# A change to a kernel

A Trainium2 kernel in raw Bass. Each change is traced through the code before it is run; then its result is given, and at the end why.

## The inputs

The reference program's inputs, by name, type and shape:

~~~text
x: float32 [64, 64, 256]
cond_256: float32 [64, 64]
L0_cond_norm_w: float32 [256, 64]
L0_cond_up_w: float32 [2048, 256]
L0_cond_down_w: float32 [256, 1024]
L1_cond_attn_gamma_w: float32 [256, 64]
L1_cond_attn_beta_w: float32 [256, 64]
L1_cond_W_q: float32 [256, 256]
L1_cond_W_k: float32 [256, 256]
L1_cond_W_v: float32 [256, 256]
L1_cond_W_o: float32 [256, 256]
L1_cond_attn_alpha_w: float32 [256, 64]
L1_cond_ffn_gamma_w: float32 [256, 64]
L1_cond_ffn_beta_w: float32 [256, 64]
L1_cond_gate_w: float32 [1024, 256]
L1_cond_hidden_w: float32 [1024, 256]
L1_cond_out_w: float32 [256, 1024]
L1_cond_out_b: float32 [256]
L1_cond_ffn_alpha_w: float32 [256, 64]
L2_cond_Wd: float32 [128, 256]
L2_cond_bd: float32 [128]
L2_cond_Wu: float32 [256, 128]
L2_cond_bu: float32 [256]
L2_cond_Wdd: float32 [32768, 64]
L2_cond_bdd: float32 [32768]
L2_cond_Wdu: float32 [32768, 64]
L2_cond_bdu: float32 [32768]
L3_cond_weight: float32 [256]
L3_cond_bias: float32 [256]
L3_cond_lin_w: float32 [256, 64]
L3_cond_lin_b: float32 [256]
~~~

## The kernel

This version passes the check below. Parts that the changes do not touch are left out, as marked.

~~~python
from contextlib import ExitStack
import numpy as np
import concourse.bass as bass
from concourse import mybir
F32 = mybir.dt.float32
F32R = mybir.dt.float32r
BF16 = mybir.dt.bfloat16
ALU = mybir.AluOpType
ACT = mybir.ActivationFunctionType
AX = mybir.AxisListType
P = 128
B, L, D = 64, 64, 256
TOKENS = B * L
HALVES = D // P
CB = 8
T = CB * L
CHUNKS = TOKENS // T
# ... lines 18 to 34 left out
def build(nc, xT, condT, condW, vecs, mask, genW, upT, downT, qkvoT, ffT, outT, out):
    ctx = ExitStack()
    with ctx:
        def sb(stack, name, shape, dt=F32):
            return stack.enter_context(nc.sbuf_tensor(name, shape, dt))
        def sem(name):
            return ctx.enter_context(nc.semaphore(name))
# ... lines 42 to 54 left out
        parity = sb(ctx, "parity", [P, 2])
        raw_a = sb(ctx, "raw_a", [P, 2 * 2048])
# ... lines 57 to 70 left out
        def setup():
            w = ExitStack()
            with w:
# ... lines 74 to 89 left out
                with nc.Block() as block:
                    @block.sync
                    def _(sp):
                        for dst, src in ((cT[0:COND], condT), (cT[COND:P], condT), (cW[:], condW), (vec[:], vecs), (parity[:], mask)):
                            sp.dma_start(dst, src).then_inc(small_in, 16)
                        sp.dma_start(x[:, :, 0:T], xTh[:, :, 0:T]).then_inc(x_in[0], 16)
                        sp.dma_start(raw_a[:].rearrange("p (k n) -> p k n", k=2), upT).then_inc(raw_ready, 16)
                        for h in range(2):
                            for j in range(2):
                                sp.dma_start(cin[h * GSTAGES:(h + 1) * GSTAGES, j], genW[GK - 1 - j, :, h]).then_inc(base_in, 16)
                        sp.dma_start(x[:, :, T:2 * T], xTh[:, :, T:2 * T]).then_inc(x_in[1], 16)
                        sp.dma_start(raw_b[:].rearrange("p (k n) -> p k n", k=8), downT).then_inc(down_in, 16)
                        for c in range(2, CHUNKS):
                            sp.dma_start(x[:, :, span(c, T)], xTh[:, :, span(c, T)]).then_inc(x_in[2], 16)
                        sp.wait_ge(c_ready, 6)
# ... lines 105 to 107 left out
                        sp.wait_ge(base_sent, 32)
# ... lines 109 to 125 left out
                    def _(dve):
                        nc.vector.memset(hsd[:], 0.0).then_inc(hs_ready, 1)
                        nc.vector.memset(ones[:], 1.0).then_inc(set_dve, 1)
                        nc.vector.memset(mean1[:], 1.0 / D).then_inc(set_dve, 1)
# ... lines 130 to 134 left out
                        for h in range(2):
                            at = slice(h * COND, (h + 1) * COND)
                            nc.vector.tensor_scalar(hsd[at, at], cT[at], 0.1, None, ALU.mult).then_inc(hs_ready, 1)
# ... lines 138 to 143 left out
                        nc.vector.tensor_tensor(w2[:], vec[:, WEIGHT, :], vec[:, WEIGHT, :], ALU.mult).then_inc(cv_dve, 1)
                        for h in range(HALVES):
                            nc.vector.tensor_scalar(cv[:, SHIFT3, h], cv[:, SHIFT3, h], vec[:, BIAS, h:h + 1],
                                                    vec[:, WEIGHT, h:h + 1], ALU.add, ALU.mult).then_inc(cv_dve, 1)
# ... lines 148 to 159 left out
                        nc.vector.scalar_tensor_tensor(out=cs[:], in0=cin[:, 1], scalar=0.1, in1=cin[:, 0],
                                                       op0=ALU.mult, op1=ALU.add).then_inc(c_ready, 1)
                        for i in range(3):
                            dve.wait_ge(c_ready, 2 * i + 1)
                            nc.vector.tensor_copy(c3[:, i], cs[:]).then_inc(c_ready, 1)
                            if i < 2:
                                dve.wait_ge(c_ready, 2 * i + 2)
                                nc.vector.tensor_tensor(cs[:], cs[:], c3[:, i], ALU.subtract).then_inc(c_ready, 1)
                        norm0.dve_lo(dve, 0, 0)
                    @block.scalar
                    def _(act):
# ... lines 171 to 181 left out
                        split_weights(act, None, raw_a[:], up_hi, up_lo, by_tile, uph_ready, upl_ready)
# ... lines 183 to 200 left out
        class InverseRoot:
            def __init__(self, s, name, eps, ms, ms_ready, used, shared=None):
                self.eps, self.ms, self.ms_ready, self.used = eps, ms, ms_ready, used
                self.base = 0
                if shared is not None:
# ... lines 206 to 217 left out
            def act_read(self, act, c, first=False):
# ... lines 219 to 222 left out
                nc.scalar.activation(self.mse[:], self.ms, ACT.Identity, bias=self.eps[:, 1:2], scale=0.5).then_inc(self.y0_ready, 1)
            def act_root(self, act, c):
                at = self.base + c
                act.wait_ge(self.y0_ready, at * 3 + 1)
                nc.scalar.activation(self.y0[:], self.mse[:], ACT.Abs_reciprocal_sqrt, scale=2.0).then_inc(self.y0_ready, 1)
                act.wait_ge(self.y0_ready, at * 3 + 2)
                nc.scalar.activation(self.y15[:], self.y0[:], ACT.Copy, scale=1.5).then_inc(self.y0_ready, 1)
            def pool_newton(self, pool, c, first=False):
                at = self.base + c
                pool.wait_ge(self.y0_ready, at * 3 + 3)
                nc.gpsimd.tensor_tensor(self.nt[:], self.mse[:], self.y0[:], ALU.mult).then_inc(self.newton, 1)
                for step in (1, 2):
                    pool.wait_ge(self.newton, at * 4 + step)
                    nc.gpsimd.tensor_tensor(self.nt[:], self.nt[:], self.y0[:], ALU.mult).then_inc(self.newton, 1)
# ... lines 237 to 239 left out
                nc.gpsimd.tensor_tensor(self.rinv[:], self.y15[:], self.nt[:], ALU.subtract).then_inc(self.newton, 1)
        class Norm(InverseRoot):
            def __init__(self, s, name, gamma, beta, ms_bank, shared=None, base=0, n_base=0):
                self.gamma, self.beta = gamma, beta
                self.xr_ready = sem(name + "_xr_ready") if shared is None else shared.xr_ready
                ms_ready = sem(name + "_ms_ready") if shared is None else shared.ms_ready
                InverseRoot.__init__(self, s, name, eps6, ms_bank, ms_ready, self.xr_ready, shared)
                self.base, self.n_base = base, n_base
                if shared is not None:
                    self.sq, self.sqs, self.n, self.hi, self.lo = shared.sq, shared.sqs, shared.n, shared.hi, shared.lo
# ... lines 250 to 255 left out
                self.hi = sb(s, name + "_hi", [P, 2, HALVES, T], F32R)
                self.lo = sb(s, name + "_lo", [P, 2, HALVES, T], F32R)
# ... lines 258 to 262 left out
            def next_layer(self, gamma, beta, ms_bank):
                return Norm(ctx, "norm", gamma, beta, ms_bank, self, self.base + CHUNKS, self.normed(CHUNKS - 1))
# ... lines 265 to 280 left out
            def dve_scale(self, dve, c, first=False):
# ... lines 282 to 285 left out
                nc.vector.tensor_tensor(self.n[:], x[:, :, span(c, T)], over_second(self.rinv[:], HALVES),
                                        ALU.mult).then_inc(self.xr_ready, 1)
            def pool_gamma(self, pool, c):
                pool.wait_ge(self.xr_ready, self.base + c + 1)
                n4 = self.n[:].rearrange("p h (b t) -> p h b t", b=CB)
                nc.gpsimd.tensor_tensor(n4, n4, over_tokens(cv[:, self.gamma, :, span(c, CB)]), ALU.mult).then_inc(self.n_ready, 1)
                if self.beta is not None:
                    pool.wait_ge(self.n_ready, self.n_base + c * 2 + 1)
                    nc.gpsimd.tensor_tensor(n4, n4, over_tokens(cv[:, self.beta, :, span(c, CB)]), ALU.add).then_inc(self.n_ready, 1)
            def normed(self, c):
                return self.n_base + (c + 1) * (1 if self.beta is None else 2)
            def act_hi(self, act, c, par):
                act.wait_ge(self.n_ready, self.normed(c))
                nc.scalar.activation(self.hi[:, par], self.n[:], ACT.Copy).then_inc(self.hi_ready, 1)
            def pool_lo(self, pool, c, par):
                pool.wait_ge(self.hi_ready, self.base + c + 1)
                nc.gpsimd.tensor_tensor(self.lo[:, par], self.n[:], self.hi[:, par].bitcast(F32),
                                        ALU.subtract).then_inc(self.lo_ready, 1)
            def dve_lo(self, dve, c, par):
                dve.wait_ge(self.hi_ready, self.base + c + 1)
                nc.vector.tensor_tensor(self.lo[:, par], self.n[:], self.hi[:, par].bitcast(F32),
                                        ALU.subtract).then_inc(self.lo_ready, 1)
            def pe_ready(self, pe, c):
                pe.wait_ge(self.lo_ready, self.base + c + 1)
        def product(out_, w_hi, w_lo, hi, lo, start, stop):
            nc.tensor.matmul(out_, w_hi, hi, start=start, stop=False)
            nc.tensor.matmul(out_, w_hi, lo, start=False, stop=False)
            return nc.tensor.matmul(out_, w_lo, hi, start=False, stop=stop)
        def split_weights(act, dve, raw, hi, lo, columns, hi_sem, lo_sem, before=0):
            for i, first in enumerate(columns):
                at, to, where = slice(first, first + 512), first // 2048, slice(first % 2048, first % 2048 + 512)
                if act is not None:
                    nc.scalar.activation(hi[to][:, where], raw[:, at], ACT.Copy).then_inc(hi_sem, 1)
# ... lines 319 to 324 stand in the diff
        norm_f = norm_a.next_layer(GAMMA_F, BETA_F, bank[4])
        k0_hi = sb(ctx, "k0_hi", [P, 2048], F32R)
        k0_lo = sb(ctx, "k0_lo", [P, 2048], F32R)
        wh_ready, wl_ready = sem("a_wh"), sem("a_wl")
        layer0_weights = ExitStack()
        up_hi = (k0_hi, sb(layer0_weights, "up_hi", [P, 2048], F32R))
        up_lo = (k0_lo, sb(layer0_weights, "up_lo", [P, 2048], F32R))
        tern = sb(layer0_weights, "tern", [P, 8, D], BF16)
# ... lines 333 to 337 left out
        def layer0():
            s = ExitStack()
            with s:
# ... lines 341 to 379 left out
                def early(c, n):
                    return isinstance(c, int) and c < n
                def norm_of(c):
                    return (early_a, c - CHUNKS) if isinstance(c, int) and c >= CHUNKS else (norm0, c)
                with nc.Block() as block:
                    @block.sync
                    def _(sp):
                        sp.dma_start(raw_a[:, 0:2048].rearrange("p (k n) -> p k n", k=2), qkvoT).then_inc(raw_ready, 16)
                        gen_base = base3.rearrange("h i n -> (h i) n")
                        def load(s, par, first):
                            if not first:
                                sp.wait_ge(gen_psum, s * 2 - 2)
                            for h in range(2):
                                sp.dma_start(gin[h * COND:(h + 1) * COND, par], genW[0:COND, s, h]).then_inc(gin_ready[par], 16)
                            sp.dma_start(gb[:, par], gen_base[:, span(s, GCOLS)]).then_inc(gin_ready[par], 16)
                        def send(s, par):
                            sp.wait_ge(gen_act, s * 2 + 2)
                            sp.dma_start(scratch[:, s], gout[:, par]).then_inc(gout_sent[par], 16)
                        load(0, 0, True)
                        load(1, 1, True)
                        with sp.Fori(1, GSTAGES // 2, 1) as i:
# ... lines 401 to 405 left out
                        sp.wait_ge(raw_ready, 32)
# ... lines 407 to 419 left out
                    def _(act):
# ... lines 421 to 425 left out
                        def generated(c, m):
# ... lines 427 to 433 left out
                            nc.scalar.activation(gout[:, m // 2 % 2, m % 2 * 512:(m % 2 + 1) * 512], bank[5], ACT.Copy).then_inc(gen_act, 1)
                        def it(c, par, what):
# ... lines 436 to 442 stand in the diff
                                if m == 0 and not early(c, 2):
                                    generated(c - 1, 7)
# ... lines 445 to 449 left out
                                if m == (4 if "c" in what else 2) and "p" in what:
# ... lines 451 to 454 left out
                                    nc.scalar.activation(r_sb[:], bank[6], ACT.Copy).then_inc(rs_ready, 1)
                                    nc.scalar.activation(s_sb[:], bank[7], ACT.Copy).then_inc(rs_ready, 1)
# ... lines 457 to 459 left out
                                if m == 5 and "r" in what:
                                    if early(c, 1):
                                        act.wait_ge(x_in[2], 16 * (CHUNKS - 2))
# ... lines 463 to 470 left out
                    def _(dve):
                        def gated(c, par, m):
                            dve.wait_ge(val_ready, c * 8 + m + 1)
                            dve.wait_ge(g_ready, c * 8 + m + 1)
                            nc.vector.tensor_tensor(h[:, par, m], bank[2 * (m % 2) + 1][:], g[:, m % 2], ALU.mult).then_inc(h_ready, 1)
                        def quantize_weights(n):
                            if n == 0:
                                dve.wait_ge(wmean, 1)
                                nc.vector.tensor_scalar(wscale[:, 1:2], bank[5][:, 0:1], 1.0 / FF, 1e-5, ALU.mult, ALU.max).then_inc(wq, 1)
                                dve.wait_ge(wq, 1)
                                nc.vector.reciprocal(wscale[:, 2:3], wscale[:, 1:2]).then_inc(wq, 1)
                                nc.vector.tensor_scalar(wscale[:, 3:4], wscale[:, 1:2], 1.0 / 127.0, None, ALU.mult).then_inc(wq, 1)
                            if n == 1:
                                dve.wait_ge(wq, 3)
                                nc.vector.tensor_scalar(wround, raw_b[:], wscale[:, 2:3], ROUND, ALU.mult, ALU.add).then_inc(wq, 1)
# ... lines 486 to 497 left out
                        def token_scales(c):
# ... lines 499 to 508 left out
                            for i in range(4):
                                nc.vector.tensor_scalar(diag[:, 1, i], ident[:], tok[:, 1, i:i + 1], wscale[:, 3:4],
                                                        ALU.mult, ALU.mult).then_inc(diag_ready, 1)
                            dve.wait_ge(tok_ready, c * 3 + 3)
                            for i in range(4):
                                nc.vector.tensor_scalar(diag[:, 0, i], ident[:], tok[:, 2, i:i + 1], 127.0,
                                                        ALU.mult, ALU.mult).then_inc(diag_ready, 1)
                        def quantize(c, par, i):
                            m2 = slice(2 * i, 2 * i + 2)
# ... lines 518 to 521 left out
                            nc.vector.tensor_tensor(h[:, par, m2], h[:, par, m2], over_second(r_sb[:], 2),
                                                    ALU.mult).then_inc(hr_ready, 1)
                            dve.wait_ge(hr_ready, c * 4 + i + 1)
                            nc.vector.tensor_scalar(q[:, m2], h[:, par, m2], ROUND, -ROUND, ALU.add, ALU.add).then_inc(q_ready, 1)
                        def leave(c):
                            for t in range(HALVES):
                                dve.wait_ge(y_ready, c * 2 + t + 1)
                                nc.vector.tensor_tensor(ys[:, t], bank[6 + t], s_sb[:], ALU.mult).then_inc(ysc_ready, 1)
                                dve.wait_ge(ysc_ready, c * 2 + t + 1)
                                xs = x[:, t, span(c, T)]
                                nc.vector.tensor_tensor(xs, xs, ys[:, t], ALU.add).then_inc(y_done, 1)
                        def it(c, par, what):
# ... lines 534 to 540 stand in the diff
                                if "c" in what:
                                    if m == 0 and "y" in what:
                                        dve.wait_ge(q_ready, c * 4 - 4)
# ... lines 544 to 561 left out
                    def _(pe):
                        def hidden(c, par, m):
# ... lines 564 to 567 left out
                            for off, done, to in ((FF, gate_ready, bank[2 * (m % 2)]), (0, val_ready, bank[2 * (m % 2) + 1])):
                                at = slice(off + m * P, off + (m + 1) * P)
                                for k in range(HALVES):
                                    mm = product(to[:], up_hi[k][:, at], up_lo[k][:, at], norm0.hi[:, par, k],
                                                 norm0.lo[:, par, k], k == 0, k == 1)
                                mm.then_inc(done, 1)
                        def generate(c, m):
                            s_par, half = m // 2 % 2, slice(m % 2 * 512, (m % 2 + 1) * 512)
# ... lines 576 to 624 left out
        def attention():
            s = ExitStack()
            with s:
                early_f = norm_f.by_bank(norm_a.ms)
# ... lines 629 to 637 stand in the diff
                rsm = sb(s, "rsm", [P, 2, 32])
                pT = sb(s, "pT", [P, 2, 2, 4, P], BF16)
                o_hi = sb(s, "o_hi", [P, HALVES, T], F32R)
                o_lo = sb(s, "o_lo", [P, HALVES, T], F32R)
                yt = sb(s, "yt", [P, HALVES, T])
                obank = bank[0]
                def pbank(c, i):
                    return bank[1 + i % 3] if early(c, 1) else bank[1]
# ... lines 646 to 653 stand in the diff
                t_ready, t_hi, t_lo = sem("a_t"), sem("a_thi"), sem("a_tlo")
                o_ready, oh_ready, ol_ready = sem("a_o"), sem("a_oh"), sem("a_ol")
                y_ready, ysc_ready, y_done = sem("a_y"), sem("a_ysc"), sem("a_ydone")
# ... lines 657 to 666 left out
                def norm_of(c):
                    return (early_f, c - CHUNKS) if isinstance(c, int) and c >= CHUNKS else (norm_a, c)
                def early(c, n):
                    return isinstance(c, int) and c < n
                with nc.Block() as block:
                    @block.sync
                    def _(sp):
                        sp.dma_start(raw_a[:].rearrange("p (k n) -> p k n", k=2), ffT).then_inc(raw_ready, 16)
# ... lines 675 to 689 stand in the diff
                            nc.gpsimd.tensor_tensor(pv, pv, over_tokens(rsm[:, half]), ALU.mult).then_inc(snorm, 1)
                        def add_output(c, t):
                            pool.wait_ge(ysc_ready, c * 2 + t + 1)
                            xs = x[:, t, span(c, T)]
                            nc.gpsimd.tensor_tensor(xs, xs, yt[:, t], ALU.add).then_inc(y_done, 1)
                        def it(c, par, what):
# ... lines 696 to 706 left out
                            if "n" in what:
                                n, k = norm_of(c + 2)
                                n.pool_newton(pool, k)
                                n, k = norm_of(c + 2)
# ... lines 711 to 719 stand in the diff
                        def q_part(c, par, t):
                            act.wait_ge(proj, c * 6 + t + 1)
# ... lines 722 to 743 stand in the diff
                            act.wait_ge(ssub, c * 4 + half * 2 + j + 1)
                            at = slice(j * 1024, (j + 1) * 1024)
                            nc.scalar.activation(pr[:, half, at], pr[:, half, at], ACT.Exp).then_inc(sexp, 1)
                        def turned(c, half, i):
                            n = c * 8 + half * 4 + i
                            act.wait_ge(t_ready, n + 1)
                            if not (early(c, 1) and half * 4 + i < 2):
                                act.wait_ge(o_ready, n - 1)
                            nc.scalar.activation(pT[:, 0, i % 2].rearrange("p g n -> p (g n)"), bank[2 + i % 2][:],
                                                 ACT.Copy).then_inc(t_hi, 1)
                        def o_part(c, half):
                            act.wait_ge(o_ready, c * 8 + half * 4 + 4)
                            if not early(c, 1):
                                act.wait_ge(y_ready, c * 2)
                            nc.scalar.activation(o_hi[:, :, half * 256:(half + 1) * 256],
                                                 obank[:].rearrange("p (t n) -> p t n", t=2), ACT.Copy).then_inc(oh_ready, 1)
# ... lines 760 to 769 stand in the diff
                            if "l" in what:
                                n, k = norm_of(c + 1)
                                n.act_hi(act, k, 1 - par)
# ... lines 773 to 791 left out
                                q_part(c + 1, 1 - par, 1)
                            if "p" in what:
                                o_part(c - 1, 0)
# ... lines 795 to 819 stand in the diff
                    @block.vector
                    def _(dve):
                        def q_part(c, par, t):
                            dve.wait_ge(q_hi, c * 2 + t + 1)
# ... lines 824 to 852 stand in the diff
                                                    score[:, 2 * j:2 * j + 2].rearrange("p g (u k) -> p (g u) k", k=L), AX.X,
                                                    ALU.max).then_inc(smax, 1)
                        def shift(c, half, j):
# ... lines 856 to 858 left out
                            nc.vector.tensor_tensor(pr[:, half, j * 1024:(j + 1) * 1024].rearrange("p (u k) -> p u k", k=L),
                                                    score[:, 2 * j:2 * j + 2].rearrange("p g (u k) -> p (g u) k", k=L),
                                                    over_tokens(mxs[:, half, j * 16:(j + 1) * 16]), ALU.subtract).then_inc(ssub, 1)
                        def sums(c, half, j):
                            dve.wait_ge(sexp, c * 4 + half * 2 + j + 1)
                            nc.vector.tensor_reduce(sm[:, half, j * 16:(j + 1) * 16],
                                                    pr[:, half, j * 1024:(j + 1) * 1024].rearrange("p (u k) -> p u k", k=L), AX.X,
# ... lines 866 to 869 left out
                        def turned(c, half, i):
                            dve.wait_ge(t_hi, c * 8 + half * 4 + i + 1)
                            nc.vector.tensor_tensor(pT[:, 1, i % 2].rearrange("p g n -> p (g n)"), bank[2 + i % 2][:],
                                                    pT[:, 0, i % 2].rearrange("p g n -> p (g n)"), ALU.subtract).then_inc(t_lo, 1)
                        def o_part(c, half):
                            dve.wait_ge(oh_ready, c * 2 + half + 1)
                            at = slice(half * 256, (half + 1) * 256)
                            nc.vector.tensor_tensor(o_lo[:, :, at], obank[:].rearrange("p (t n) -> p t n", t=2),
                                                    o_hi[:, :, at].bitcast(F32), ALU.subtract).then_inc(ol_ready, 1)
                        def leave(c, t):
                            dve.wait_ge(y_ready, c * 2 + t + 1)
                            dve.wait_ge(snorm, c * 2 + 2)
                            nc.vector.tensor_tensor(yt[:, t].rearrange("p (b k) -> p b k", b=CB),
                                                    bank[1][:].rearrange("p (b k) -> p b k", b=CB),
                                                    over_tokens(cv[:, ALPHA_A, t, span(c, CB)]), ALU.mult).then_inc(ysc_ready, 1)
                        for t in range(2):
                            q_part(0, 0, t)
                        for t in range(2):
                            k_part(0, 0, t)
                        for j in range(2):
                            v_part(0, j)
                        def it(c, par, what):
# ... lines 892 to 900 left out
                            if "w" in what:
                                leave(c - 2, 1)
                            if "p" in what:
# ... lines 904 to 911 stand in the diff
                                turned(c - 1, 0, 3)
                            if "x" in what:
                                q_part(c + 1, 1 - par, 1)
                            if "c" in what:
                                maxima(c, 0, 0)
                            if "p" in what:
                                o_part(c - 1, 0)
# ... lines 919 to 929 stand in the diff
                            if "c" in what:
                                sums(c, 0, 0)
# ... lines 932 to 935 left out
                            if "x" in what:
                                v_part(c + 1, 0)
                            if "p" in what:
                                turned(c - 1, 1, 3)
                            if "x" in what:
                                v_part(c + 1, 1)
# ... lines 942 to 947 left out
                    def _(pe):
                        def project(c, par, what_, i):
                            to = pbank(c, 2 * what_ + i)
                            if what_ < 2:
                                at = slice(i * P, (i + 1) * P)
                                for k in range(HALVES):
                                    mm = product(to[:], w[0][:, k, what_, at], w[1][:, k, what_, at], norm_a.hi[:, par, k],
                                                 norm_a.lo[:, par, k], k == 0, k == 1)
                            else:
                                for j in range(2):
                                    at = slice((2 * i + j) * P, (2 * i + j + 1) * P)
                                    part = to[:, j * D:(j + 1) * D]
                                    for k in range(HALVES):
                                        mm = product(part, norm_a.hi[:, par, k, at], norm_a.lo[:, par, k, at], w[0][:, k, 2],
# ... lines 962 to 971 left out
                        def project_k(c, par, t):
                            if early(c, 1):
                                if t == 1:
                                    pe.wait_ge(q_lo, 1)
# ... lines 976 to 991 stand in the diff
                        def scores(c, par, half, i):
                            pair, t = i // 2, i % 2
                            if i == 0:
# ... lines 995 to 1001 stand in the diff
                                    b = half * 4 + pair * 2 + e
                                    for g in range(4):
                                        rows = slice(32 * g, 32 * g + 32)
                                        mm = nc.tensor.matmul(
                                            score[e * L:(e + 1) * L, g, pair * 256 + t * P:pair * 256 + (t + 1) * P],
                                            qT[rows, par, pq, t, b * L:(b + 1) * L], kB[rows, par, pk, t, b],
# ... lines 1008 to 1020 left out
                        def weigh(c, par, half, i):
                            pair, t = i // 2, i % 2
                            pe.wait_ge(t_lo, c * 8 + half * 4 + i + 1)
                            if i == 0:
# ... lines 1025 to 1038 stand in the diff
                        def output(c, t, projected):
                            if t == 0:
                                pe.wait_ge(ol_ready, c * 2 + 2)
                                if projected:
                                    pe.wait_ge(v_lo, c * 2 + 6)
                                elif early(c, CHUNKS - 1):
# ... lines 1045 to 1049 left out
                            at = slice(t * P, (t + 1) * P)
# ... lines 1051 to 1059 left out
                        def it(c, par, what):
# ... lines 1061 to 1074 left out
                            if "n" in what:
                                if "w" in what:
                                    pe.wait_ge(ysc_ready, c * 2 - 2)
                                else:
                                    pe.wait_ge(v_lo, c * 2 + 2)
# ... lines 1080 to 1125 left out
        wd = raw_a[:].rearrange("p (c h b n) -> p c h b n", c=2, h=HALVES, b=CB)
        w_ready = [sem("b_w0"), sem("b_w1")]
        def load_generated(sp, c, par):
            rows = scratch.rearrange("(h b) q n -> h b (q n)", h=2)[:, span(c, CB)]
            half = BN * D // 2
            for h in range(2):
                sp.dma_start(wd[:, par, h], rows[h, :, 0:half].rearrange("b (p n) -> p b n", n=BN)).then_inc(w_ready[par], 16)
            for h in range(2):
                sp.dma_start(wu[h * 64:(h + 1) * 64, par],
                             rows[h, :, half:2 * half].rearrange("b (p n) -> p b n", n=D)).then_inc(w_ready[par], 16)
        def feed_forward():
            s = ExitStack()
            with s:
                norm = norm_f
                ff_hi = (k0_hi, sb(s, "ff_hi", [P, 2048], F32R))
                ff_lo = (k0_lo, sb(s, "ff_lo", [P, 2048], F32R))
# ... lines 1142 to 1162 left out
                def early(c, m, n):
                    return isinstance(c, int) and c * 8 + m < n
                with nc.Block() as block:
                    @block.sync
                    def _(sp):
                        sp.wait_ge(fh_ready, 8)
                        sp.wait_ge(fl_ready, 8)
                        for c in range(2):
                            load_generated(sp, c, c)
                        for par in range(2):
                            sp.wait_ge(w_ready[par], 64)
# ... lines 1174 to 1183 left out
                    def _(act):
                        split_weights(act, None, raw_a[:], ff_hi, ff_lo, by_tile, fh_ready, fl_ready)
# ... lines 1186 to 1190 left out
                        def high(c, m):
# ... lines 1192 to 1194 left out
                            nc.scalar.activation(h_hi[:, m % 4], h[:, m % 4], ACT.Copy).then_inc(hh_ready, 1)
                        def it(c, par, what):
                            for m in range(MT):
                                if "c" in what:
                                    silu(c, m)
                                if m == 0 and early(c, 0, 1):
                                    split_weights(act, None, raw_b[:], (out_hi,), (out_lo,), (0, 512, 1024, 1536), fh_ready, fl_ready)
# ... lines 1202 to 1214 left out
                    def _(dve):
                        split_weights(None, dve, raw_a[:], ff_hi, ff_lo, by_tile, fh_ready, fl_ready)
                        def gated(c, m):
# ... lines 1218 to 1222 left out
                            nc.vector.tensor_tensor(h[:, m % 4], bank[2 * (m % 2) + 1][:], g[:, m % 2], ALU.mult).then_inc(h_ready, 1)
                        def low(c, m):
                            dve.wait_ge(hh_ready, c * 8 + m + 1)
                            nc.vector.tensor_tensor(h_lo[:, m % 4], h[:, m % 4], h_hi[:, m % 4].bitcast(F32),
                                                    ALU.subtract).then_inc(hl_ready, 1)
                        def leave(c):
                            dve.wait_ge(used, c * 8 + 8)
                            for t in range(HALVES):
                                nc.vector.scalar_tensor_tensor(
                                    out=ys[:, t].rearrange("p (b k) -> p b k", b=CB), in0=bank[6 + t].rearrange("p (b k) -> p b k", b=CB),
                                    scalar=vec[:, OUT_B, t:t + 1], in1=over_tokens(cv[:, ALPHA_F, t, span(c, CB)]),
                                    op0=ALU.add, op1=ALU.mult).then_inc(ysc_ready, 1)
# ... lines 1235 to 1296 left out
        def bottleneck():
            s = ExitStack()
            with s:
# ... lines 1300 to 1311 left out
                o_ready = sem("b_o")
# ... lines 1313 to 1323 left out
                def early(c, n):
                    return isinstance(c, int) and c < n
                with nc.Block() as block:
                    @block.sync
                    def _(sp):
                        def load(c, par):
                            sp.wait_ge(up_ready, c * 2 - 2)
                            load_generated(sp, c, par)
                        def send(c, par):
                            sp.wait_ge(o_ready, c * 2 + 2)
                            for h in range(HALVES):
                                sp.dma_start(out[h * P:(h + 1) * P, span(c, T)], o[:, par, h]).then_inc(sent[par], 16)
# ... lines 1336 to 1343 left out
                        for par in range(2):
                            sp.wait_ge(sent[par], 16 * CHUNKS)
# ... lines 1346 to 1352 left out
                    def _(act):
                        def take(c, par):
                            if not early(c, 2):
                                act.wait_ge(z_ready, c * 2 - 2)
                            nc.scalar.activation(x_now[:, par], x[:, :, span(c, T)], ACT.Copy).then_inc(xs_ready, 1)
# ... lines 1358 to 1386 left out
                    def _(dve):
                        def it(c, par, what):
                            if "p" in what:
                                dve.wait_ge(mean_ready, c)
                                if not early(c, 3):
                                    dve.wait_ge(o_ready, c * 2 - 4)
                                nc.vector.tensor_tensor(zc[:, 1 - par], z[:, 1 - par], over_second(bank[3][:], HALVES),
                                                        ALU.subtract).then_inc(zc_ready, 1)
                            if "o" in what:
                                dve.wait_ge(root.newton, c * 4 - 4)
                                dve.wait_ge(sq_ready, c - 1)
                                nc.vector.tensor_tensor(zc[:, par], zc[:, par], over_second(root.rinv[:], HALVES), ALU.mult).then_inc(zr_ready, 1)
# ... lines 1399 to 1409 left out
                            if "o" in what:
# ... lines 1411 to 1413 left out
                                for t in range(HALVES):
                                    nc.vector.scalar_tensor_tensor(
                                        out=o[:, par, t].rearrange("p (b k) -> p b k", b=CB),
                                        in0=zc[:, par, t].rearrange("p (b k) -> p b k", b=CB), scalar=w2[:, t:t + 1],
                                        in1=over_tokens(cv[:, SHIFT3, t, span(c - 2, CB)]), op0=ALU.mult, op1=ALU.add).then_inc(o_ready, 1)
# ... lines 1419 to 1500 left out
~~~

## The check

Each version is built for the chip and then run in the instruction-level simulator with its race detector on. The run must end, and the outputs must be finite and agree with the reference within bounds. A version can fail by a data race, a semaphore race, a deadlock, NaN or inf, wrong values, a read of memory that it has not written, or a refusal by the build. The simulator fills memory that was never written with NaN and refuses most reads of bytes that still belong to an earlier tile. The race detector takes semaphore waits and drains, with what follows from them, as order. Queue order serves between TensorE's matmuls and transposes, except in the row-tile case below; on another engine it does not order a compute instruction's write after an earlier compute instruction's read, whatever the distance. It also counts as data races, when nothing orders them, two engines on one PSUM bank and 32-partition quadrant, reads included; two matmuls from different row tiles of one tiling mode into one bank and quadrant; and two Pool instructions in which different Q7 cores both read or both write the same 16 partitions, the cores being counted from each operand's start partition. A wait on an engine's compute instruction covers its earlier compute instructions. Most reads of SBUF or PSUM bytes last written under another tensor's name are refused, padding included.

## Change 1, to the kernel above

~~~diff
--- before.py
+++ after.py
@@ -319,6 +319,23 @@
                 if dve is not None:
                     dve.wait_ge(hi_sem, before + i + 1)
                     nc.vector.tensor_tensor(lo[to][:, where], raw[:, at], hi[to][:, where].bitcast(F32), ALU.subtract).then_inc(lo_sem, 1)
+        def by_parity(cols):
+            return cols.rearrange("p (h j d) -> p j h d", h=2, d=16)
+        def split_qkvo(act, dve, raw, hi, lo, hi_sem, lo_sem):
+            for k in range(2):
+                qk, v, o = (slice(k * 1024 + a, k * 1024 + b) for a, b in ((0, 512), (512, 768), (768, 1024)))
+                v_raw = raw[:, v].rearrange("p (j h d) -> p j h d", h=2, d=16)
+                if act is not None:
+                    nc.scalar.activation(hi[:, qk], raw[:, qk], ACT.Copy).then_inc(hi_sem, 1)
+                    nc.scalar.activation(by_parity(hi[:, v]), v_raw, ACT.Copy).then_inc(hi_sem, 1)
+                    nc.scalar.activation(hi[:, o], raw[:, o], ACT.Copy).then_inc(hi_sem, 1)
+                if dve is not None:
+                    dve.wait_ge(hi_sem, k * 3 + 1)
+                    nc.vector.tensor_tensor(lo[:, qk], raw[:, qk], hi[:, qk].bitcast(F32), ALU.subtract).then_inc(lo_sem, 1)
+                    dve.wait_ge(hi_sem, k * 3 + 2)
+                    nc.vector.tensor_tensor(by_parity(lo[:, v]), v_raw, by_parity(hi[:, v]).bitcast(F32), ALU.subtract).then_inc(lo_sem, 1)
+                    dve.wait_ge(hi_sem, k * 3 + 3)
+                    nc.vector.tensor_tensor(lo[:, o], raw[:, o], hi[:, o].bitcast(F32), ALU.subtract).then_inc(lo_sem, 1)
         by_tile = [k * 2048 + part * FF + group * 512 for group in range(2) for part in range(2) for k in range(2)]
         norm0 = Norm(ctx, "norm", SCALE0, None, bank[4])
         norm_a = norm0.next_layer(GAMMA_A, BETA_A, bank[1][:])
@@ -436,7 +453,7 @@
                             if "c" not in what and "p" in what:
                                 act.wait_ge(val_ready, CHUNKS * 8)
                                 act.wait_ge(raw_ready, 32)
-                                split_weights(act, None, raw_a[:], (k0_hi,), (k0_lo,), (0, 512, 1024, 1536), wh_ready, wl_ready)
+                                split_qkvo(act, None, raw_a[:], k0_hi[:], k0_lo[:], wh_ready, wl_ready)
                             for m in range(MT):
                                 if "c" in what:
                                     gelu(c, m)
@@ -534,7 +551,7 @@
                             if "p" in what:
                                 token_max(c - 1, 1 - par)
                             if "c" not in what and "p" not in what:
-                                split_weights(None, dve, raw_a[:], (k0_hi,), (k0_lo,), (0, 512, 1024, 1536), wh_ready, wl_ready)
+                                split_qkvo(None, dve, raw_a[:], k0_hi[:], k0_lo[:], wh_ready, wl_ready)
                             for m in range(MT):
                                 if early(c, 1) and m >= 4:
                                     quantize_weights(m - 4)
@@ -629,9 +646,8 @@
                 w = [a[:].rearrange("p (k m n) -> p k m n", k=2, m=4) for a in (k0_hi, k0_lo)]
                 qT = sb(s, "qT", [P, 2, 2, HALVES, T], BF16)
                 kB = sb(s, "kB", [P, 2, 2, HALVES, CB, 2 * L], BF16)
-                km = sb(s, "km", [P, 2, CB, 2, L])
                 vT = sb(s, "vT", [P, 2, 4, D], BF16)
-                vB = sb(s, "vB", [P, 2, 2, CB, D], BF16)
+                vB = sb(s, "vB", [P, 2, 2, CB, 2, P], BF16)
                 pr = sb(s, "pr", [P, 2, 2048])
                 mxs = sb(s, "mxs", [P, 2, 32])
                 sm = sb(s, "sm", [P, 2, 32])
@@ -646,8 +662,8 @@
                 zero_ready = sem("a_zero")
                 proj = sem("a_proj")
                 q_hi, q_lo = sem("a_qhi"), sem("a_qlo")
-                k_mask, k_hi, k_lo = sem("a_km"), sem("a_khi"), sem("a_klo")
-                v_hi, v_lo, v_put = sem("a_vhi"), sem("a_vlo"), sem("a_vput")
+                k_hi, k_lo = sem("a_khi"), sem("a_klo")
+                v_hi, v_lo, v_put = sem("a_vhi"), sem("a_vlo"), [sem("a_vput0"), sem("a_vput1")]
                 s_ready = sem("a_s")
                 smax, ssub, sexp = sem("a_smax"), sem("a_ssub"), sem("a_sexp")
                 ssum, srec, snorm = sem("a_ssum"), sem("a_srec"), sem("a_snorm")
@@ -675,15 +691,22 @@
                         for par in range(2):
                             sp.wait_ge(gout_sent[par], 16 * (GSTAGES // 2))
                         sp.dma_start(raw_b[:].rearrange("p (k n) -> p k n", k=8), outT).then_inc(raw_ready, 16)
+                        def place_v(c, par):
+                            sp.wait_ge(v_lo, c * 2 + 2)
+                            if c >= 2:
+                                sp.wait_ge(o_ready, c * 8 - 8)
+                            for bp in range(2):
+                                for hp in range(2):
+                                    dst = vB[hp * L:(hp + 1) * L, par].rearrange("p s (a e) h n -> p s a e h n", e=2)[:, :, :, bp, hp]
+                                    src = vT[bp * L:(bp + 1) * L].rearrange("p s a (h n) -> p s a h n", h=2)[:, :, :, hp]
+                                    sp.dma_start(dst, src).then_inc(v_put[par], 16)
+                        sp.wait_ge(zero_ready, 1)
+                        for c in range(CHUNKS):
+                            place_v(c, c % 2)
                         sp.wait_ge(raw_ready, 64)
                     @block.gpsimd
                     def _(pool):
                         nc.gpsimd.memset(vB[:], 0.0).then_inc(zero_ready, 1)
-                        def k_part(c, par, t):
-                            pool.wait_ge(k_hi, c * 2 + t + 1)
-                            nc.gpsimd.tensor_tensor(kB[:, par, 1, t].rearrange("p b k -> p (b k)"),
-                                                    km[:, t].rearrange("p b h k -> p (b h k)"),
-                                                    kB[:, par, 0, t].rearrange("p b k -> p (b k)"), ALU.subtract).then_inc(k_lo, 1)
                         def normalize(c, half):
                             pool.wait_ge(srec, c * 2 + half + 1)
                             pv = pr[:, half].rearrange("p (u k) -> p u k", k=L)
@@ -711,9 +734,6 @@
                                 n.pool_gamma(pool, k)
                             if "c" in what:
                                 normalize(c, 0)
-                            if "x" in what:
-                                k_part(c + 1, 1 - par, 0)
-                                k_part(c + 1, 1 - par, 1)
                         schedule(it, pool.Fori)
                     @block.scalar
                     def _(act):
@@ -722,22 +742,16 @@
                             if not early(c, 2):
                                 act.wait_ge(s_ready, c * 2 - 2)
                             nc.scalar.activation(qT[:, par, 0, t], pbank(c, t)[:], ACT.Copy, scale=0.25).then_inc(q_hi, 1)
-                        def k_masks(c, t):
+                        def k_part(c, par, t):
                             act.wait_ge(proj, c * 6 + t + 3)
-                            if not early(c, 1):
-                                act.wait_ge(k_hi, c * 2 + t - 1)
-                                act.wait_ge(k_lo, c * 2 + t - 1)
                             for hp in range(2):
-                                nc.scalar.activation(km[:, t, :, hp, :], pbank(c, 2 + t)[:].rearrange("p (b k) -> p b k", b=CB), ACT.Copy,
-                                                     scale=parity[:, hp:hp + 1]).then_inc(k_mask, 1)
-                        def k_part(c, par, t):
-                            act.wait_ge(k_mask, c * 4 + t * 2 + 2)
-                            nc.scalar.activation(kB[:, par, 0, t].rearrange("p b k -> p (b k)"),
-                                                 km[:, t].rearrange("p b h k -> p (b h k)"), ACT.Copy).then_inc(k_hi, 1)
-                        def v_part(c, j):
+                                nc.scalar.activation(kB[:, par, 0, t, :, hp * L:(hp + 1) * L],
+                                                     pbank(c, 2 + t)[:].rearrange("p (b k) -> p b k", b=CB), ACT.Copy,
+                                                     scale=parity[:, hp:hp + 1]).then_inc(k_hi, 1)
+                        def v_part(c, par, j):
                             act.wait_ge(proj, c * 6 + 5 + j)
                             if not early(c, 1):
-                                act.wait_ge(v_put, c * 8)
+                                act.wait_ge(v_put[1 - par], c * 32 + par * 32)
                             nc.scalar.activation(vT[:, 0, 2 * j:2 * j + 2].rearrange("p a n -> p (a n)"), pbank(c, 4 + j)[:],
                                                  ACT.Copy).then_inc(v_hi, 1)
                         def exps(c, half, j):
@@ -760,10 +774,9 @@
                         for t in range(2):
                             q_part(0, 0, t)
                         for t in range(2):
-                            k_masks(0, t)
                             k_part(0, 0, t)
                         for j in range(2):
-                            v_part(0, j)
+                            v_part(0, 0, j)
                         def it(c, par, what):
                             if "p" in what:
                                 turned(c - 1, 0, 0)
@@ -795,25 +808,23 @@
                             if "p" in what:
                                 turned(c - 1, 1, 0)
                             if "x" in what:
-                                k_masks(c + 1, 0)
+                                k_part(c + 1, 1 - par, 0)
                             if "p" in what:
                                 turned(c - 1, 1, 1)
                             if "c" in what:
                                 exps(c, 0, 0)
                             if "x" in what:
-                                k_masks(c + 1, 1)
+                                k_part(c + 1, 1 - par, 1)
                             if "p" in what:
                                 turned(c - 1, 1, 2)
                             if "c" in what:
                                 exps(c, 0, 1)
                             if "x" in what:
-                                k_part(c + 1, 1 - par, 0)
-                                v_part(c + 1, 0)
-                                k_part(c + 1, 1 - par, 1)
+                                v_part(c + 1, 1 - par, 0)
                             if "p" in what:
                                 turned(c - 1, 1, 3)
                             if "x" in what:
-                                v_part(c + 1, 1)
+                                v_part(c + 1, 1 - par, 1)
                             if "p" in what:
                                 o_part(c - 1, 1)
                         schedule(it, act.Fori)
@@ -824,29 +835,18 @@
                             nc.vector.scalar_tensor_tensor(out=qT[:, par, 1, t], in0=pbank(c, t)[:], scalar=0.25, in1=qT[:, par, 0, t],
                                                            op0=ALU.mult, op1=ALU.subtract).then_inc(q_lo, 1)
                         def k_part(c, par, t):
-                            dve.wait_ge(k_hi, c * 2 + t + 1)
-                            nc.vector.tensor_tensor(kB[:, par, 1, t].rearrange("p b k -> p (b k)"),
-                                                    km[:, t].rearrange("p b h k -> p (b h k)"),
-                                                    kB[:, par, 0, t].rearrange("p b k -> p (b k)"), ALU.subtract).then_inc(k_lo, 1)
+                            for hp in range(2):
+                                dve.wait_ge(k_hi, c * 4 + t * 2 + hp + 1)
+                                at = slice(hp * L, (hp + 1) * L)
+                                nc.vector.scalar_tensor_tensor(out=kB[:, par, 1, t, :, at],
+                                                               in0=pbank(c, 2 + t)[:].rearrange("p (b k) -> p b k", b=CB),
+                                                               scalar=parity[:, hp:hp + 1], in1=kB[:, par, 0, t, :, at],
+                                                               op0=ALU.mult, op1=ALU.subtract).then_inc(k_lo, 1)
                         def v_part(c, j):
                             dve.wait_ge(v_hi, c * 2 + j + 1)
                             at = slice(2 * j, 2 * j + 2)
                             nc.vector.tensor_tensor(vT[:, 1, at].rearrange("p a n -> p (a n)"), pbank(c, 4 + j)[:],
                                                     vT[:, 0, at].rearrange("p a n -> p (a n)"), ALU.subtract).then_inc(v_lo, 1)
-                        def v_place(c, par):
-                            dve.wait_ge(v_lo, c * 2 + 2)
-                            if early(c, 1):
-                                dve.wait_ge(zero_ready, 1)
-                            if not early(c, 2):
-                                dve.wait_ge(o_ready, c * 8 - 8)
-                            for part in range(2):
-                                for bp in range(2):
-                                    for hp in range(2):
-                                        dst = vB[hp * L:(hp + 1) * L, par, part].rearrange(
-                                            "p (a e) (j h d) -> p a e j h d", e=2, h=2, d=16)[:, :, bp, :, hp, :]
-                                        src = vT[bp * L:(bp + 1) * L, part].rearrange(
-                                            "p a (j h d) -> p a j h d", h=2, d=16)[:, :, :, hp, :]
-                                        nc.vector.tensor_copy(dst, src).then_inc(v_put, 1)
                         def maxima(c, half, j):
                             dve.wait_ge(s_ready, c * 2 + half + 1)
                             nc.vector.tensor_reduce(mxs[:, half, j * 16:(j + 1) * 16],
@@ -904,8 +904,6 @@
                                 sums(c - 1, 1, 0)
                                 turned(c - 1, 0, 2)
                                 sums(c - 1, 1, 1)
-                            if "c" in what:
-                                v_place(c, par)
                             if "x" in what:
                                 q_part(c + 1, 1 - par, 0)
                             if "p" in what:
@@ -919,11 +917,16 @@
                                 turned(c - 1, 1, 0)
                             if "c" in what:
                                 maxima(c, 0, 1)
+                            if "x" in what:
+                                k_part(c + 1, 1 - par, 0)
+                            if "c" in what:
                                 shift(c, 0, 0)
                             if "p" in what:
                                 turned(c - 1, 1, 1)
                             if "c" in what:
                                 shift(c, 0, 1)
+                            if "x" in what:
+                                k_part(c + 1, 1 - par, 1)
                             if "n" in what:
                                 n, k = norm_of(c + 2)
                                 n.dve_scale(dve, k)
@@ -976,16 +979,16 @@
                             elif t == 0:
                                 pe.wait_ge(q_lo, c * 2 + 2)
                             else:
-                                pe.wait_ge(k_mask, c * 4 + 2)
+                                pe.wait_ge(k_lo, c * 4 + 2)
                             project(c, par, 1, t)
                         def project_v(c, par, j):
                             if early(c, 1):
                                 if j == 0:
                                     pe.wait_ge(q_lo, 2)
                                 else:
-                                    pe.wait_ge(k_mask, 2)
+                                    pe.wait_ge(k_lo, 2)
                             elif j == 0:
-                                pe.wait_ge(k_mask, c * 4 + 4)
+                                pe.wait_ge(k_lo, c * 4 + 4)
                             else:
                                 pe.wait_ge(v_lo, c * 2 + 1)
                             project(c, par, 2, j)
@@ -995,7 +998,7 @@
                                 if not (early(c, 1) and half == 0):
                                     pe.wait_ge(ssub, c * 4 + half * 2)
                                 if half == 0:
-                                    pe.wait_ge(k_lo, c * 2 + 2)
+                                    pe.wait_ge(k_lo, c * 4 + 4)
                                     pe.wait_ge(q_lo, c * 2 + 2)
                             for n, (pq, pk) in enumerate(((0, 0), (0, 1), (1, 0))):
                                 for e in range(2):
@@ -1025,14 +1028,14 @@
                                 if not (early(c, 1) and half == 0):
                                     pe.wait_ge(ol_ready, c * 2 + half)
                                 if half == 0:
-                                    pe.wait_ge(v_put, c * 8 + 8)
+                                    pe.wait_ge(v_put[par], c * 32 - par * 32 + 64)
                             for e in range(2):
                                 b = half * 4 + pair * 2 + e
                                 for n, (pv, pp) in enumerate(((0, 0), (0, 1), (1, 0))):
                                     for g in range(4):
                                         at = t * 256 + (pair * 2 + e) * L
                                         mm = nc.tensor.matmul(obank[32 * g:32 * g + 32, at:at + L],
-                                                              vB[:, par, pv, b, t * P + 32 * g:t * P + 32 * g + 32],
+                                                              vB[:, par, pv, b, :, t * 64 + 16 * g:t * 64 + 16 * g + 16],
                                                               pT[:, pp, i % 2, g, e * L:(e + 1) * L], start=(n == 0), stop=(n == 2),
                                                               tile_position=(0, 32 * g))
                             mm.then_inc(o_ready, 1)
~~~

### Trace

1. Hunks in the diff's order.
   - `split_qkvo`/`by_parity` are new. They write `k0_hi`/`k0_lo` in six pieces, with the v columns reordered from (j h d) to (h j d), and increment `wh_ready`/`wl_ready`.
   - Two call sites in layer0 (ACT, DVE) use it.
   - `km` is dropped and `vB` becomes `[P, 2, 2, CB, 2, P]`.
   - `k_mask` is dropped and `v_put` becomes a pair.
   - Sync gains `place_v` (four DMAs per chunk). Pool loses `k_part`.
   - ACT `k_part` writes masked `kB` hi straight from PSUM. ACT `v_part` waits on the `v_put` pair.
   - DVE `k_part` computes lo from PSUM with `scalar_tensor_tensor`. DVE `v_place` is gone.
   - ACT and DVE schedules are shifted.
   - PE waits go from `k_mask` to `k_lo`, and PE `weigh` gets a new stationary slice and a new `v_put` count.

2. `split_qkvo` indices. For k=0, qk is 0:512, v 512:768 and o 768:1024; k=1 adds 1024. Together they cover 2048 columns, all of `k0_hi`. In `w`, m=2 is v, so only v is reordered. DVE waits 1,2,3 and then 4,5,6, matching three ACT increments per k. ACT's `act.wait_ge(val_ready, CHUNKS * 8)` still precedes the overwrite of `up_hi[0]`, and DVE inherits it through `hi_sem`. Does some other reader count four on `wl_ready`? Those lines, if any, are left out.

3. Is the new v layout consistent? Projected v columns are (h, j, d), 128 per h. `place_v` takes `h n` with index hp, so n = 16j + d. `dst` is `vB[hp*64.., par]` at sequence (a, e=bp) and h=hp, shape [64, 2, 4, 128]; `src` is `vT[bp*64..]`, also [64, 2, 4, 128]. `weigh` reads `vB[:, par, pv, b, :, t * 64 + 16 * g:...+16]`, which is h, then d, for j = 4t+g. The old slice `t*128+32g..+32` held the same j with (h, d), so there are 32 columns in the same order. Rows with hp≠h keep the zeros of `nc.gpsimd.memset(vB[:], 0.0)`, ordered before the DMAs by `sp.wait_ge(zero_ready, 1)`. Values agree.

4. `v_put` counts. Each chunk adds 4×16=64 to its own parity.
   - PE waits `c*32 - par*32 + 64`: c=0 → 64, c=1 → 64, c=2 → 128, c=7 → 224-32+64=256, four chunks of parity 1. Correct.
   - ACT for chunk c waits `v_put[1-par] >= c*32 + par*32`: c=1 → `v_put[0]` 64, c=2 → `v_put[1]` 64, c=7 → `v_put[0]` 256. Correct.
   - The Trainium skill's DMA page says only the full increment shows that all data landed, and that two DMAs sharing a semaphore can fill an intermediate count. Here every wait is for the whole total of all DMAs issued so far on that semaphore, so no partial count meets it. The next chunk of that parity is issued only after `o_ready, c * 8 - 8`, and that weighing itself waited for the full count.

5. `vT` and `vB` reuse. `vT` hi of chunk c+1 is written after chunk c's DMAs finish, by ACT's wait; lo follows through `v_hi`. `vB[par]` is overwritten at chunk c after `o_ready` 8c-8, which covers chunks 0 to c-2. The removed `v_place` waits (`v_lo`, `zero_ready`, `o_ready`) all reappear on sync. This closes.

6. `kB` reuse. ACT `q_part(c)` waits `s_ready, c * 2 - 2` earlier in its own stream, so chunk c-2's scores are over before `kB[:, par, 0]` is rewritten; DVE's lo follows `k_hi`. Dropping the Pool copy leaves one `k_lo` producer. Counts: four per chunk, and `scores` waits `c * 4 + 4`. Right.

7. PSUM reuse by PE. After chunk 0 every projection uses `bank[1]`. k1 waits `k_lo, c*4+2` and v0 waits `c*4+4`. DVE's hp=1 instruction waited for ACT's hp=1, so both readers are covered. In chunk 0, v1 goes to `bank[1 + 5 % 3]` = bank 3, last used by k0, and `k_lo` 2 covers it. This closes.

8. Now the two readers of the k bank against each other. ACT, for t, issues:
   `for hp in range(2): nc.scalar.activation(kB[:, par, 0, t, :, hp*L:...], pbank(c, 2 + t)[:]..., scale=parity[:, hp:hp + 1]).then_inc(k_hi, 1)`
   with no wait between the two. DVE:
   `dve.wait_ge(k_hi, c * 4 + t * 2 + hp + 1)`, then `scalar_tensor_tensor(..., in0=pbank(c, 2 + t)[:]...)`.
   Take c=0, t=0, bank 3. ACT hp=0 raises `k_hi` to 1, and ACT goes on to hp=1, which reads bank 3 again. DVE's wait is for 1, so its hp=0 instruction may start and reads bank 3 across all 128 partitions. Does anything order ACT hp=1 against DVE hp=0? DVE waits for `k_hi` 2 only before its own hp=1 instruction. ACT hp=1 waits only on `proj`. A wait covers earlier instructions of the engine signalled, not the following one. Nothing orders them.

9. Do two reads matter? The Trainium skill's PSUM page says two engines on one bank and quadrant at once raise `PSUM_COLLISION`, reads against reads included, and the check counts that as a data race. The old code had no such overlap: ACT alone read the k bank and lo came from `km` in SBUF. `q_part` and `v_part` are safe because ACT reads once and DVE follows. The pattern recurs for t=1 and for every later chunk.

10. Remaining places.
    - Operands: `scalar_tensor_tensor` has one PSUM tensor input, a `[P, 1]` scalar, and bf16 output to SBUF, which is legal. The `vB` DMAs touch SBUF only.
    - Space falls by `km`, 8192 bytes per partition.
    - Cycle check: ACT runs `k_part(c+1, 0)` before `exps(c, 0, 0)`. DVE runs it before `shift(c, 0, 0)` and needs only ACT's earlier work and `proj`. `k_part(c+1, 1)` on ACT follows `exps(c, 0, 0)`, whose shift DVE has already issued. Much of the PE order is left out; no cycle shows in printed lines.

11. Weighing. Layout, counts and buffer reuse hold. The unordered ACT hp=1 and DVE hp=0 reads of one PSUM bank exist on every schedule, first in the attention prologue of chunk 0. Values would otherwise be right, so the forecast is that the race detector reports a PSUM bank conflict there.

Verdict before the run: it fails with a data race (chance of passing: 5 in 100).

### Result

The version was refused by the build.

~~~text
AssertionError: matmul: the stationary operand (lhsT) lowers to [[8192, 128], [128, 2], [1, 16]], which must be a [K, M] pattern with exactly one free dimension (got 3 dims including the partition dim); slice or rearrange lhsT so its free dims merge (the compiler back end: "RHS AP can only have one free dimension")
  line 1128, in _: schedule(it, pe.Fori)
  line 675, in schedule: engine_iter(1, 1, "cpxnl")
  line 1070, in it: weigh(c - 1, 1 - par, 0, 0)
  line 1037, in weigh: mm = nc.tensor.matmul(obank[32 * g:32 * g + 32, at:at + L],
~~~

## Trying a fix

The message refuses the stationary operand in `weigh`: partition [8192, 128] plus two free dims, [128, 2] and [1, 16]. They come from `vB[:, par, pv, b, :, t * 64 + 16 * g:t * 64 + 16 * g + 16]`: the change stores columns as (h j d), so the two h groups lie 128 apart while d steps by 1. Step 3 compared the order of the 32 columns, not the pattern's form. A repair that keeps `place_v`'s DMAs as they are must give (h, d) one step while each h stays one run of 128. Order (h d j) does both: (h, d) steps by 8, since 16 * 8 = 128. Restoring (j h d) in `vB` would break the DMA runs into 16 elements and add a dimension. The separate race of step 8 needs DVE to wait for both ACT reads of the k bank.

~~~diff
--- before.py
+++ after.py
@@ -321,5 +321,5 @@
                     nc.vector.tensor_tensor(lo[to][:, where], raw[:, at], hi[to][:, where].bitcast(F32), ALU.subtract).then_inc(lo_sem, 1)
         def by_parity(cols):
-            return cols.rearrange("p (h j d) -> p j h d", h=2, d=16)
+            return cols.rearrange("p (h d j) -> p j h d", h=2, d=16)
         def split_qkvo(act, dve, raw, hi, lo, hi_sem, lo_sem):
             for k in range(2):
@@ -648,5 +648,5 @@
                 kB = sb(s, "kB", [P, 2, 2, HALVES, CB, 2 * L], BF16)
                 vT = sb(s, "vT", [P, 2, 4, D], BF16)
-                vB = sb(s, "vB", [P, 2, 2, CB, 2, P], BF16)
+                vB = sb(s, "vB", [P, 2, 2, CB, D], BF16)
                 pr = sb(s, "pr", [P, 2, 2048])
                 mxs = sb(s, "mxs", [P, 2, 32])
@@ -698,5 +698,5 @@
                             for bp in range(2):
                                 for hp in range(2):
-                                    dst = vB[hp * L:(hp + 1) * L, par].rearrange("p s (a e) h n -> p s a e h n", e=2)[:, :, :, bp, hp]
+                                    dst = vB[hp * L:(hp + 1) * L, par].rearrange("p s (a e) (h n) -> p s a e h n", e=2, h=2)[:, :, :, bp, hp]
                                     src = vT[bp * L:(bp + 1) * L].rearrange("p s a (h n) -> p s a h n", h=2)[:, :, :, hp]
                                     sp.dma_start(dst, src).then_inc(v_put[par], 16)
@@ -837,5 +837,5 @@
                         def k_part(c, par, t):
                             for hp in range(2):
-                                dve.wait_ge(k_hi, c * 4 + t * 2 + hp + 1)
+                                dve.wait_ge(k_hi, c * 4 + t * 2 + 2)
                                 at = slice(hp * L, (hp + 1) * L)
                                 nc.vector.scalar_tensor_tensor(out=kB[:, par, 1, t, :, at],
@@ -1036,5 +1036,5 @@
                                         at = t * 256 + (pair * 2 + e) * L
                                         mm = nc.tensor.matmul(obank[32 * g:32 * g + 32, at:at + L],
-                                                              vB[:, par, pv, b, :, t * 64 + 16 * g:t * 64 + 16 * g + 16],
+                                                              vB[:, par, pv, b].rearrange("p (n j) -> p n j", j=8)[:, :, t * 4 + g],
                                                               pT[:, pp, i % 2, g, e * L:(e + 1) * L], start=(n == 0), stop=(n == 2),
                                                               tile_position=(0, 32 * g))
~~~

The operand becomes 32 columns at step 8, one free dimension, in the same (h, d) order for j = 4t + g. Projection, `vT` and `vB` share the (h d j) order, and the DMA runs and space stay as they were. DVE now starts after both ACT reads of the k bank, and ACT waits for nothing of that DVE work, so no cycle arises. Left-out waits and the strided stationary operand remain the risks. Chance of passing: 80 in 100.

The patched version passed the check.

The run confirms that the build takes the new operand and that the check finds no race or wrong value; it was not run on a chip. Both faults are cured, though no run tested the `k_hi` hunk alone. It gives up only DVE's hp=0 read beside ACT's hp=1 read. "ACT waits for nothing of that DVE work" is false: after chunk 0, `proj` for t=1 follows PE's `pe.wait_ge(k_lo, c * 4 + 2)`. No cycle follows, since ACT's two reads for one t need no DVE read of that t.

## Why change 1 failed

The deciding rule comes from the build's message: the stationary operand must have exactly one free dimension. Two free dims merge only where the outer step equals the inner step times the inner count, and 16·1 is not 128. Before the change, `vB[:, par, pv, b, t * P + 32 * g:t * P + 32 * g + 32]` was one contiguous run of 32, which protected this matmul.

The second fault, which no run reported, has the rule of step 9: two engines' reads of one PSUM bank and quadrant need an order. Before the change only ACT read the k bank.

On a chip. The build refuses this version, so no program exists and nothing reaches a chip.

The trace in hindsight. Step 3 counted "32 columns in the same order" and stopped at "Values agree". Step 10 listed operands under "Operands:" but checked only `scalar_tensor_tensor` and the DMAs, so the changed matmul slice was never written out as steps and counts. It was assumed that 32 columns in two runs are as good as one run.

Step 11 repeated the omission in "Layout, counts and buffer reuse hold": the layout could not feed this matmul. It forecast a report from the race detector, but a build refusal precedes any run. The conflict of steps 8 and 9 stands on the printed lines. Whether the detector would report it in this version was not shown, since the build stopped first. The patched version does not have it: `dve.wait_ge(k_hi, c * 4 + t * 2 + 2)` now precedes both DVE reads.

To carry over. When a layout change alters a matmul's stationary slice, write the slice as [step, count] pairs and check that all its free dims merge into one: the outer step must equal the inner step times the inner count.
